# A change to a kernel

A Trainium2 kernel in raw Bass. Each change is traced through the code before it is run; then its result is given, and at the end why.

## The inputs

From the reference program:

~~~python
kernel_name = 'mk_flamingo_gated_d2_seqx_r4_4aa9a5'
~~~

The reference program's inputs, by name, type and shape:

~~~text
x: float32 [16, 256, 256]
ctx_768: float32 [16, 256, 192]
mask_BxS2_bk0: bool [16, 256]
g_xattn: float32 [2]
g_ffn: float32 [2]
L0_xattn_ln_x_g: float32 [192]
L0_xattn_ln_x_b: float32 [192]
L0_xattn_ln_l_g: float32 [256]
L0_xattn_ln_l_b: float32 [256]
L0_xattn_qn_g: float32 [64]
L0_xattn_kn_g: float32 [64]
L0_xattn_Wq: float32 [256, 256]
L0_xattn_Wkv: float32 [512, 192]
L0_xattn_Wlkv: float32 [512, 256]
L0_xattn_Wo: float32 [256, 256]
L0_xattn_bo: float32 [256]
L0_ffn_Wg: float32 [8, 256]
L0_ffn_W1: float32 [8, 352, 256]
L0_ffn_W2: float32 [8, 352, 256]
L0_ffn_W3: float32 [8, 256, 352]
L0_ffn_Ws1: float32 [352, 256]
L0_ffn_Ws2: float32 [352, 256]
L0_ffn_Ws3: float32 [256, 352]
L1_xattn_Wq: float32 [256, 256]
L1_xattn_bq: float32 [256]
L1_xattn_Wk: float32 [192, 256]
L1_xattn_bk: float32 [256]
L1_xattn_Wv: float32 [192, 256]
L1_xattn_bv: float32 [256]
L1_ffn_w_red: float32 [256, 16]
L1_ffn_wg: float32 [8, 16]
L1_ffn_W1: float32 [8, 256, 512]
L1_ffn_b1: float32 [8, 512]
L1_ffn_W2: float32 [8, 512, 256]
L1_ffn_b2: float32 [8, 256]
~~~

## The kernel

This version passes the check below. Parts that the changes do not touch are left out, as marked.

~~~python
import itertools
import numpy as np
import concourse.bass as bass
from concourse import mybir
from contextlib import ExitStack
F32 = mybir.dt.float32
F16 = mybir.dt.float16
I32 = mybir.dt.int32
U8 = mybir.dt.uint8
ALU = mybir.AluOpType
ACT = mybir.ActivationFunctionType
AX = mybir.AxisListType
ds = bass.ds
P = 128
B, S, C = 16, 256, 256
DC = 192
H, D = 4, 64
T = S // P
# ... lines 19 to 36 left out
EARLY1, HEAD1, FULL_FROM = 16, 15, B - 5
# ... lines 38 to 40 left out
class Chain:
    def __init__(self, eng, sem, base=0):
        self.eng, self.sem, self.base, self.n = eng, sem, base, 0
    def link(self, ins):
        self.mark(ins)
        self.wait()
    def mark(self, ins):
        self.n += 1
        ins.then_inc(self.sem, 1)
    def wait(self):
        self.eng.wait_ge(self.sem, self.base + self.n)
# ... lines 52 to 58 left out
def program(nc, a, out):
    root = ExitStack()
    with root:
        def sb(name, shape, dt=F32, ctx=root):
            return ctx.enter_context(nc.sbuf_tensor(name, shape, dt))
        def sem(name, ctx=root):
            return ctx.enter_context(nc.semaphore(name))
        def dram(name, shape, dt=F32):
# ... lines 67 to 71 left out
        g["XR"] = sb("residual", [P, NT, C])
# ... lines 73 to 78 left out
        g["mhalf"] = sb("minus_half", [P, 32])
        g["epst"] = sb("eps_tile", [P, 4])
# ... lines 81 to 104 left out
def on_left(nc, ctx):
    return lambda name, shape, dt=F32: ctx.enter_context(nc.sbuf_tensor(name, shape, dt))
def on_right(nc, ctx):
    return lambda name, shape, dt=F32: ctx.enter_context(nc.sbuf_tensor(name, shape, dt, side="right"))
def phase_constants(nc, a, g):
    with ExitStack() as c:
        sem = lambda n: phase_semaphore(nc, g, n)
        filled, chosen, gates_in, gates_done = sem("c_filled"), sem("c_chosen"), sem("c_gates_in"), sem("c_gates_done")
        graw = c.enter_context(nc.sbuf_tensor("gates_raw", [P, 4], F32))
        with nc.Block() as block:
# ... lines 115 to 123 left out
            def _(v):
                v.memset(g["ones"][:], 1.0)
                v.memset(g["mhalf"][:], -0.5)
                v.memset(g["epst"][:], EPS)
# ... lines 128 to 139 left out
            def _(pool):
                pool.memset(g["ident"][:], 0.0).then_inc(chosen, 1)
                pool.memset(g["triu"][:], 1.0).then_inc(chosen, 1)
                pool.wait_ge(chosen, 2)
# ... lines 144 to 147 left out
class Weights:
# ... lines 149 to 170 left out
    def high(self, act, j, q):
        loads = 1 + len(self.second[q])
        act.wait_ge(self.landed[q], (j - q) * (8 * loads) + 16 * loads)
        act.sem_inc(self.g["carried_a"], 1)
        for stage, rows, width, high, _, at in self.pieces(j, q):
            ins = act.activation(high[0:rows, ds(at, width)], stage, ACT.Copy, scale=WSCALE)
        ins.then_inc(self.high_done, 1)
    def low(self, v, j, q):
        v.wait_ge(self.high_done, j + 1)
        for stage, rows, width, high, low, at in self.pieces(j, q):
            ins = v.scalar_tensor_tensor(low[0:rows, ds(at, width)], stage, WSCALE, high[0:rows, ds(at, width)], ALU.mult, ALU.subtract)
        ins.then_inc(self.low_done, 1)
class NextWeights:
# ... lines 184 to 196 left out
    def load(self, eng, i, q):
        if not isinstance(i, int) or i >= 4:
            eng.wait_ge(self.low_done, i - 2)
            eng.sem_inc(self.g["carried_a"], 1)
# ... lines 201 to 205 left out
    def high(self, act, i, q):
        high, _, at = self.place(i, q)
        act.wait_ge(self.landed[q], (i - q) * 4 + 16)
        act.sem_inc(self.g["carried_a"], 1)
        act.activation(high[:, ds(at, C)], self.stage[q][:], ACT.Copy, scale=WSCALE).then_inc(self.high_done, 1)
    def low(self, v, i, q):
        high, low, at = self.place(i, q)
        v.wait_ge(self.high_done, i + 1)
        v.scalar_tensor_tensor(low[:, ds(at, C)], self.stage[q][:], WSCALE, high[:, ds(at, C)], ALU.mult, ALU.subtract).then_inc(self.low_done, 1)
def count(value):
    return max(value, 0) if isinstance(value, int) else value
def within(i, n):
    return not isinstance(i, int) or 0 <= i < n
def over_batches(eng, first, step, last=B - 3, peeled=4, stop=B + 2):
# ... lines 220 to 227 left out
class Route:
    def __init__(self, nc, g, take, tag, K, SL, PR, RUN, rows, wg):
        self.nc, self.g, self.K, self.SL, self.PR, self.RUN, self.rows, self.wg = nc, g, K, SL, PR, RUN, rows, wg
        sb = lambda n, s, d=F32: take(f"{tag}_{n}", s, d)
        sem = lambda n: phase_semaphore(nc, g, f"{tag}_{n}")
        self.mv = sb("mean_var", [P, T, 2])
        self.st = sb("stats", [P, T, 6])
        self.rstd = sb("rstd", [P, T])
# ... lines 236 to 249 left out
        self.zrow = [sb(f"z_halves{p}", [P, T, rows.shape[1]]) for p in range(2)]
        halves = lambda p: [self.zrow[p][:, t, 0:C].bitcast(F16) for t in range(T)]
        self.zhalf = [halves(p) for p in range(2)]
        self.zT = sb("z_cols", [P, KC, S])
        self.stats_ready = sem("stats_ready")
        self.rstd_ready = sem("rstd_ready")
        self.z_ready = sem("z_ready")
        self.z_turned = sem("z_turned")
        self.z_high, self.z_low = sem("z_high"), sem("z_low")
# ... lines 259 to 271 left out
        self.stored = [sem(f"stored{p}") for p in range(2)]
        self.step = sem("route_step")
        self.stat_step = sem("route_stat_step")
        self.pool_step = sem("route_pool_step")
        self.steps = 27 if K == 2 else 19
        self.chosen_steps = 15 if K == 2 else 9
    def pool_rstd(self, pool, n):
        ch = Chain(pool, self.pool_step, n * 2)
        pool.wait_ge(self.stats_ready, n + 1)
        ch.link(pool.tensor_tensor(self.rstd[:], self.mv[:, :, 1], self.g["epst"][:, 0:T], ALU.add))
        ch.mark(pool.tensor_tensor(self.rstd[:], self.rstd[:], self.g["mhalf"][:, 0:T], ALU.pow))
        ch.wait()
        pool.sem_inc(self.rstd_ready, 1)
    def vector_stats(self, v, n, x):
        ch = Chain(v, self.stat_step, n * T)
        v.sem_inc(self.g["carried_v"], 1)
        for t in range(T):
            ch.mark(v.bn_stats(self.st[:, t, :], x[:, t, :]))
        ch.wait()
        v.sem_inc(self.g["carried_v"], 1)
        for t in range(T):
            ins = v.bn_aggr(self.mv[:, t, :], self.st[:, t, :])
        ins.then_inc(self.stats_ready, 1)
    def vector_z(self, v, n, x):
        v.wait_ge(self.rstd_ready, n + 1)
        v.wait_ge(self.z_turned, count(n))
        v.wait_ge(self.z_low, count(n))
        for t in range(T):
            ins = v.tensor_scalar(self.z[:, t, :], x[:, t, :], self.mv[:, t, 0:1], self.rstd[:, t:t + 1], ALU.subtract, ALU.mult)
        ins.then_inc(self.z_ready, 1)
    def act_z_high(self, act, n, p, shared):
# ... lines 303 to 306 left out
        for t in range(T):
            ins = act.activation(self.zhalf[p][t][:, 0:C], self.z[:, t, :], ACT.Copy)
        ins.then_inc(self.z_high, 1)
    def pool_z_low(self, pool, n, p):
# ... lines 311 to 316 stand in the diff
        for k in range(KC):
            for t in range(T):
                ins = pe.transpose(bank[:, k, t * P:(t + 1) * P], self.z[:, t, k * P:(k + 1) * P], self.g["ident"][:])
# ... lines 320 to 341 left out
    def vector_choose(self, v, n, p, logits, beside=None):
        ch = Chain(v, self.step, n * self.steps)
        bc = lambda x: x.unsqueeze(2).to_broadcast([P, T, E])
        def link(ins):
            ch.mark(ins)
            if beside:
                beside(ch.n - 1)
            ch.wait()
        v.wait_ge(self.logits_ready, n + 1)
        link(v.tensor_copy(self.L[:], logits))
        v.sem_inc(self.logits_copied, 1)
        src = self.L
        for k in range(self.K):
# ... lines 355 to 359 left out
            if k == 0 and self.K == 2:
                link(v.scalar_tensor_tensor(self.work[:], self.oh[0][:], -BIG, self.L[:], ALU.mult, ALU.add))
                src = self.work
        if self.K == 2:
            ch.link(v.tensor_tensor(self.A[:], self.oh[0][:], self.oh[1][:], ALU.add))
        else:
            link(v.tensor_copy(self.A[:], self.oh[0][:]))
        v.sem_inc(self.assigned_ready, 1)
        ch.mark(v.tensor_tensor(self.d[:, :, 0:E], self.L[:], bc(self.m[0][:]), ALU.subtract))
        ch.mark(v.tensor_tensor(self.d[:, :, E], self.m[self.K - 1][:], self.m[0][:], ALU.subtract))
        ch.wait()
        v.sem_inc(self.shifted_ready, 1)
        assert ch.n == self.chosen_steps, ch.n
    def vector_slots(self, v, n, p, prefix, beside=None):
        ch = Chain(v, self.step, n * self.steps)
        ch.n = self.chosen_steps
        links = itertools.count()
        def link(ins):
            ch.mark(ins)
            if beside:
                beside(next(links))
            ch.wait()
        v.wait_ge(self.exp_ready, n + 1)
        link(v.tensor_reduce(self.sum[:], self.ex[:, :, 0:E], AX.X, ALU.add))
        link(v.reciprocal(self.sum[:], self.sum[:]))
        if self.K == 1:
            v.wait_ge(self.z_high, n + 1)
            ch.mark(v.tensor_scalar(self.zrow[p][:, :, SCALE], self.sum[:], self.g["gate"][:, 3:4], 1.0 / WSCALE, ALU.mult, ALU.mult))
            ch.mark(v.tensor_copy(self.zrow[p][:, :, NUMBER], self.number[:]))
            ch.mark(v.tensor_scalar(self.number[:], self.number[:], float(S), None, ALU.add))
# ... lines 390 to 393 left out
        link(v.tensor_tensor(self.pos[:], prefix[:, 0:T, :], self.RUN[:].unsqueeze(1).to_broadcast([P, T, E]), ALU.add))
        ch.mark(v.tensor_tensor(self.RUN[:], self.RUN[:], prefix[:, T, :], ALU.add))
        for k in range(self.K):
            link(v.tensor_tensor(self.eq[:], self.oh[k][:], self.pos[:], ALU.mult))
            if k == 0:
                v.sem_inc(self.prefix_read, 1)
            link(v.tensor_reduce(self.slf[:, :, k], self.eq[:], AX.X, ALU.add))
# ... lines 401 to 403 left out
        v.sem_inc(self.idx_ready, 1)
        assert ch.n == self.steps, ch.n
    def act_tokens(self, act, n, p):
        act.wait_ge(self.scattered[p], count((n - p) * (8 * T)))
        act.wait_ge(self.stats_ready, n + 1)
        act.sem_inc(self.g["carried_a"], 1)
        act.activation(self.zrow[p][:, :, TOKEN:TOKEN + C], self.g["XR"][:, ds(n * T, T), :], ACT.Copy).then_inc(self.tokens_copied, 1)
    def pool_scatter(self, pool, n, p):
        if self.K == 1:
            pool.wait_ge(self.tokens_copied, n + 1)
        pool.wait_ge(self.z_low, n + 1)
        pool.wait_ge(self.idx_ready, n + 1)
        pool.sem_inc(self.g["carried"], 1)
# ... lines 417 to 425 left out
class Table:
    def __init__(self, nc, g, layer, space, name, tiles=None, at=0, full=False, rest_of=None):
# ... lines 428 to 435 left out
        def take(*shape, dt=F32):
            size = int(np.prod(shape))
            z = next(z for z, (x, at) in enumerate(left) if at + size <= x.shape[1])
# ... lines 439 to 441 left out
            return x.rearrange("p (a b) -> p a b", b=shape[-1]) if len(shape) == 2 else x
        self.after, self.part, self.more = take(self.routed, E1), take(self.routed, E1), take(E, NT)
        self.tiota, self.tf, self.jiota, self.jf = take(tiles, dt=I32), take(tiles), take(NT, dt=I32), take(NT)
        self.cnt, self.scan, self.before, self.base, self.steps = take(E), take(E1), take(E1), take(E1), take(E1)
# ... lines 446 to 461 left out
    def vector_link(self, v, i):
        RUN, g, tiles, routed, E1 = self.RUN, self.g, self.tiles, self.routed, self.E1
        tf, jf, cnt, more, scan, before, base, steps = self.tf, self.jf, self.cnt, self.more, self.scan, self.before, self.base, self.steps
        after, part, row, ex = self.after, self.part, self.row, self.ex
# ... lines 466 to 468 left out
        if i == 0:
            self.chain = Chain(v, self.step)
        ch = self.chain
        ch.wait()
        if i == 0:
            if self.full:
                ch.mark(v.scalar_tensor_tensor(cnt, RUN[:], float(1 - P), self.start, ALU.add, ALU.subtract))
            else:
                ch.mark(v.tensor_copy(self.runi, RUN[:]))
                ch.mark(tt(cnt, RUN[:], self.start, ALU.subtract))
        elif i == 1:
            v.sem_inc(self.run_ready, 1)
            v.wait_ge(self.numbered, 6)
            ch.mark(tt(more, cnt.unsqueeze(2).to_broadcast([P, E, NT]), jf.unsqueeze(1).to_broadcast([P, E, NT]), ALU.is_gt))
        elif i == 2:
            ch.mark(v.tensor_reduce(before[:, 1:E1], more, AX.X, ALU.add))
        elif i == 3:
            ch.mark(tt(scan[:, 1:E1], before[:, 1:E1], before[:, 0:E], ALU.add))
        elif i == 4:
            ch.mark(tt(before[:, 2:E1], scan[:, 2:E1], scan[:, 0:E - 1], ALU.add))
        elif i == 5:
            ch.mark(tt(before[:, 5:E1], before[:, 5:E1], before[:, 1:5], ALU.add))
        elif i == 6:
            ch.mark(v.scalar_tensor_tensor(base, before, -float(P), base, ALU.mult, ALU.add))
            if self.full:
                ch.mark(v.tensor_scalar(self.taken, before, float(tiles), float(P), ALU.min, ALU.mult))
        elif i == 7:
            ch.mark(v.tensor_copy(steps[:, 0:1], base[:, 0:1]))
            ch.mark(tt(steps[:, 1:E1], base[:, 1:E1], base[:, 0:E], ALU.subtract))
            if self.full:
                ch.mark(tt(self.next_start, self.taken[:, 1:E1], self.taken[:, 0:E], ALU.subtract))
        elif i == 8:
            ch.mark(tt(after, tf[:, 0:routed].unsqueeze(2).to_broadcast(full), before.unsqueeze(1).to_broadcast(full), ALU.is_ge))
            if self.full:
                ch.mark(tt(self.next_start, self.next_start, self.start, ALU.add))
        elif i == 9:
            ch.mark(tt(part, after, steps.unsqueeze(1).to_broadcast(full), ALU.mult))
            ch.mark(v.tensor_reduce(ex[:, first:tiles], after[:, :, 1 - self.layer0:E], AX.X, ALU.add))
# ... lines 507 to 518 left out
        else:
            v.sem_inc(self.ready, 1)
# ... lines 521 to 524 left out
    def pad(self, eng, experts):
        eng.wait_ge(self.run_ready, 1)
        for e in experts:
            r = eng.value_load(self.runi[0:1, e:e + 1], min_val=e * REG, max_val=e * REG + NTOK)
            eng.dma_start(self.rows[ds(r, P), :], self.g["padding"][:, 0:self.rows.shape[1]]).then_inc(self.padded, 16)
    def finish(self, eng):
        eng.wait_ge(self.padded, 16 * E)
def phase_layer0(nc, a, g, l1):
    NS1 = DC - P
    with ExitStack() as c:
        attention = ExitStack()
        attention_right = on_right(nc, attention)
        sb = lambda n, s, d=F32: attention_right(f"a0_{n}", s, d)
# ... lines 538 to 543 left out
        rt = Route(nc, g, attention_right, "r0", 2, g["SL0"], g["PR0"], g["RUN0"], g["z0"], wg)
# ... lines 545 to 558 left out
        st, mv, r1, r2 = sb("stats", [P, 4, 6]), sb("mean_var", [P, 4, 2]), sb("rstd", [P, 4]), sb("rstd2", [P, 2])
# ... lines 560 to 584 left out
        last = B - 1
        consts_in, consts_ready, const_step = sem("consts_in"), sem("consts_ready"), sem("const_step")
        landed = [sem(f"landed{p}") for p in range(2)]
        s1_stats, s1_rstd, s1_norm, s1_turned, s1_cols = (sem(f"s1_{x}") for x in ("stats", "rstd", "norm", "turned", "cols"))
# ... lines 589 to 607 left out
        with nc.Block() as block:
            @block.sync
            def _(sp):
                def load(m, p):
                    sp.wait_ge(landed[p], count((m - p) * 16))
                    sp.dma_start(g["XR"][:, ds(m * T, T), :], a["x"][ds(m * S, S), :].rearrange("(t p) c -> p t c", p=P)).then_inc(landed[p], 16)
                    sp.wait_ge(s1_norm, count(m - 1))
                    sp.dma_start(cin[p][:], a["ctx"][ds(m * S, S), :].rearrange("(t p) c -> p t c", p=P)).then_inc(landed[p], 16)
                def store(m, p):
                    sp.wait_ge(rt.z_low, m + 1)
# ... lines 618 to 651 left out
            def _(pool):
                def rstd(m):
                    ch = Chain(pool, p1, m * P1)
                    pool.wait_ge(s1_stats, m + 1)
                    ch.link(pool.tensor_tensor(r1[:], mv[:, :, 1], g["epst"][:], ALU.add))
                    ch.link(pool.tensor_tensor(r1[:], r1[:], g["mhalf"][:, 0:4], ALU.pow))
                    ch.link(pool.tensor_tensor(r2[:], mv[:, 0:T, 1], r1[:, 0:T], ALU.mult))
                    ch.link(pool.tensor_tensor(r2[:], r2[:], r1[:, 0:T], ALU.mult))
                    ch.link(pool.tensor_tensor(r2[:], r2[:], g["epst"][:, 0:T], ALU.add))
                    ch.link(pool.tensor_tensor(r2[:], r2[:], g["mhalf"][:, 0:T], ALU.pow))
                    ch.link(pool.tensor_tensor(r1[:, 0:T], r1[:, 0:T], r2[:], ALU.mult))
                    pool.sem_inc(s1_rstd, 1)
                    assert ch.n == P1, ch.n
# ... lines 665 to 669 left out
                def q_scales(m):
                    pool.wait_ge(s1_qn, count(m))
                    pool.wait_ge(s1_ssq, m + 1)
                    pool.tensor_tensor(rq[:], ss[:, 0:8], g["mhalf"][:, 0:8], ALU.pow).then_inc(s1_rq, 1)
                def k_scales(m, p):
                    pool.wait_ge(exps, count(16 * (m - 1)))
                    pool.wait_ge(s1_ss, m + 1)
                    pool.tensor_tensor(rr[p][:], ss[:, 8:24], g["mhalf"][:, 0:16], ALU.pow).then_inc(s1_rr, 1)
# ... lines 678 to 697 left out
            def _(act):
# ... lines 699 to 735 left out
                def exps_of(m, p, i):
# ... lines 737 to 741 left out
                    act.sem_inc(g["carried_a"], 1)
# ... lines 743 to 751 left out
                def step(n, q):
                    core, front, tail = within(n, B), within(n + 1, B), within(n - 1, B)
# ... lines 754 to 789 left out
                    if isinstance(n, int) and n == -1:
                        act.wait_ge(consts_ready, 1)
# ... lines 792 to 816 left out
            def _(v):
                def split_weights():
                    for i, (w, halved) in enumerate(split):
                        v.wait_ge(w_high, i + 1)
                        v.scalar_tensor_tensor(halved[1], w, WSCALE, halved[0], ALU.mult, ALU.subtract).then_inc(w_low, 1)
                def constants():
# ... lines 823 to 838 left out
                    v.sem_inc(consts_ready, 3)
                chains = {}
                def pre_stats(m, p, i):
                    if i == 0:
                        chains["front"] = Chain(v, d0, m * D0)
                        v.wait_ge(landed[p], (m - p) * 16 + 32)
                        v.sem_inc(g["carried_v"], 1)
# ... lines 846 to 850 left out
                def pre_mean_var(m):
                    chains["front"].wait()
                    v.sem_inc(g["carried_v"], 1)
# ... lines 854 to 856 left out
                def pre_norm(m, p, i):
                    if i == 0:
                        v.wait_ge(s1_turned, count(2 * m))
                        v.wait_ge(s1_rstd, m + 1)
                        v.sem_inc(g["carried_v"], 1)
                    if i < 2:
                        v.tensor_scalar(cn[:, i, :], cin[p][:, i, :], mv[:, 2 + i, 0:1], r1[:, 2 + i:3 + i], ALU.subtract, ALU.mult)
                    else:
                        ins = v.tensor_scalar(xn[:, i - 2, :], XRTile(g["XR"], m)[:, i - 2, :], mv[:, i - 2, 0:1], r1[:, i - 2:i - 1], ALU.subtract, ALU.mult)
                        if i == 3:
                            ins.then_inc(s1_norm, 1)
                def front_lat_low(m):
                    v.wait_ge(s1_high, 2 * m + 1)
                    v.tensor_tensor(lTs[1][:], lT[:], lTs[0][:], ALU.subtract).then_inc(s1_low, 1)
                def front_ctx_low(m):
                    v.wait_ge(s1_high, 2 * m + 2)
                    v.tensor_tensor(cTs[1][:, 0, :], cT[:, 0, :], cTs[0][:, 0, :], ALU.subtract)
                    v.tensor_tensor(cTs[0][NS1:P, 1, :], cT[0:NS1, 1, :], cTs[0][0:NS1, 1, :], ALU.subtract).then_inc(s1_low, 1)
                def front_k_low(m, p, i):
                    v.wait_ge(freed_act, 3 * m + 2 + i)
                    v.tensor_tensor(kTs[p][1][:, i, :], kT[:, i, :], kTs[p][0][:, i, :], ALU.subtract).then_inc(k_low, 1)
                def front_q_low(m, p):
                    v.wait_ge(s1_qT, m + 1)
                    v.scalar_tensor_tensor(qTs[p][1][:].rearrange("p k s -> p (k s)"), RB[1][:], gqk[:, 0:1],
                                           qTs[p][0][:].rearrange("p k s -> p (k s)"), ALU.mult, ALU.subtract).then_inc(q_low, 1)
                def tail_o_low(m):
                    v.wait_ge(s2_cols, m + 1)
                    v.tensor_tensor(onTs[1][:].rearrange("p k s -> p (k s)"), TA[:], onTs[0][:].rearrange("p k s -> p (k s)"), ALU.subtract).then_inc(o_low, 1)
                def front_squares(m, p):
# ... lines 886 to 892 left out
                    v.sem_inc(s1_ssq, 1)
# ... lines 894 to 896 left out
                def front_sums(m):
# ... lines 898 to 900 left out
                    v.sem_inc(s1_ss, 1)
# ... lines 902 to 913 left out
                def tail_on(m):
                    chains["tail"].wait()
# ... lines 916 to 920 left out
                def tail_x1(m):
# ... lines 922 to 925 left out
                    v.sem_inc(s2_read, 1)
# ... lines 927 to 929 left out
                def step(n, q):
                    front, tail = within(n + 1, B), within(n - 1, B)
# ... lines 932 to 1004 left out
                v.sem_inc(next_weights.low_done, 1)
# ... lines 1006 to 1041 left out
            def _(pe):
# ... lines 1043 to 1120 left out
                def products(m, p, i):
                    pair, jt = divmod(i, 4)
                    if i == 0:
                        pe.wait_ge(freed_dve, 2 * m + 2)
                        pe.wait_ge(s2_on, count(m))
                    pe.wait_ge(exps, 16 * m + 2 * i + 2)
                    for x in range(2):
                        h = 2 * pair + x
                        for t in range(T):
                            ins = pe.matmul(O[t][:, h * (D + 1):(h + 1) * (D + 1)], pm[x][:, jt, t * P:(t + 1) * P], va[p][:, jt, h, :],
                                            start=i + x == 0, stop=i + x == 8)
                    ins.then_inc(pv, 1)
# ... lines 1133 to 1148 left out
                def step(n, q):
                    core, front, tail = within(n, B), within(n + 1, B), within(n - 1, B)
                    m, f = n - 1, n + 1
                    if isinstance(n, int) and n == 0:
                        pe.wait_ge(consts_ready, 2)
# ... lines 1154 to 1244 left out
class XRTile:
    def __init__(self, xr, n):
        self.xr, self.n = xr, n
    def __getitem__(self, k):
        _, t, _ = k
        return self.xr[:, ds(self.n * T + t, 1), :].rearrange("p o c -> p (o c)")
def pad_dummies(sp, g, rows, dummy, done):
    for d in range(E):
        sp.dma_start(rows[dummy + d * P:dummy + (d + 1) * P, :], g["padding"][:, 0:rows.shape[1]]).then_inc(done, 16)
# ... lines 1254 to 1306 left out
class Experts:
    def __init__(self, nc, g, take, layer, out, firsts, turned, results, next_weights):
# ... lines 1309 to 1319 left out
        self.rows = self.zd.shape[0]
        sb = lambda n, s, d=F32: take(f"e{layer}_{n}", s, d)
# ... lines 1322 to 1348 left out
    def sp_step(self, sp, s, q):
        i, p = s + 3, (q + 3) % self.NZ
        if within(i, self.tiles):
            if self.layer == 0 and isinstance(i, int) and i < NT:
# ... lines 1353 to 1360 left out
    def pool_step(self, pool, s, q):
        i, y = s - 1, (q - 1) % self.NY
        if within(i, self.tiles):
            pool.wait_ge(self.b2_scaled, i + 1)
            pool.tensor_tensor(self.yb[y][:], self.yb[y][:], self.tokens[y][:, 0:C], ALU.add).then_inc(self.offset_ready, 1)
        i, p = s - 3, (q - 3) % self.NY
        if within(i, self.tiles):
            pool.wait_ge(self.y_out, i + 1)
            pool.sem_inc(self.g["carried"], 1)
# ... lines 1370 to 1406 left out
    def act_step(self, act, experts, s, q, filling):
        layer, F, g = self.layer, self.F, self.g
        i, p = s - 3, (q + 1) % 2
        if within(i, self.tiles) and layer == 0:
            act.wait_ge(self.y_out, i + 1)
            act.sem_inc(g["carried_a"], 1)
# ... lines 1413 to 1416 left out
        if within(i, self.tiles) and layer == 1:
            r = act.value_load(g["tabrow"][0:1, ds(i, 1)], min_val=0, max_val=self.rows - P)
            act.wait_ge(self.y_out, count(i - self.NZ + 1))
            act.sem_inc(g["carried_a"], 1)
# ... lines 1421 to 1451 left out
    def vector_step(self, v, experts, s, q, filling):
        layer, F, g = self.layer, self.F, self.g
        i, p = s, q % 2
        if within(i, self.tiles) and layer == 1:
# ... lines 1456 to 1458 left out
            v.scalar_tensor_tensor(self.act_out[:], self.GU[p][0][:, 0:F], 1.0 / WSCALE, g["b1"][:, ds(e * F, F)], ALU.mult, ALU.add).then_inc(self.biased, 1)
# ... lines 1460 to 1462 left out
        if within(i, self.tiles) and layer == 1:
# ... lines 1464 to 1468 left out
            v.scalar_tensor_tensor(self.ys[y][:], self.Y[(q + 1) % 2], token[:, SCALE - TOKEN:SCALE - TOKEN + 1], self.yb[y][:], ALU.mult, ALU.add).then_inc(self.y_out, 1)
# ... lines 1470 to 1475 left out
        if within(i, self.tiles):
            v.wait_ge(self.y_done, count(i - 1))
            v.wait_ge(self.hhigh, i + 1)
            v.tensor_tensor(self.hl[p][:].rearrange("p k s -> p (k s)"), self.HT[p % self.NH][:, 0:self.HW],
                            self.hh[p][:].rearrange("p k s -> p (k s)"), ALU.subtract).then_inc(self.hlow, 1)
# ... lines 1481 to 1484 left out
def phase_layer1(nc, a, g, out):
    with ExitStack() as c:
        sb = lambda n, s, d=F32: c.enter_context(nc.sbuf_tensor(f"a1_{n}", s, d))
# ... lines 1488 to 1492 left out
        numbers = sb("first_numbers", [P, T], I32)
        ONES = DC - P
# ... lines 1495 to 1501 stand in the diff
        qT = [sb(f"q_cols{p}", [P, KC, S]) for p in range(2)]
        vt = [sb(f"v_tokens{p}", [P, T, C]) for p in range(2)]
        nmax, esum, rs = sb("minus_max", [P, T]), sb("exp_sum", [P, T]), sb("exp_rsum", [P, T])
        pm, pT = sb("probs", [P, T, S]), sb("prob_cols", [P, T, S])
        BT, BC = pb("turn"), pb("turn_ctx")
# ... lines 1507 to 1512 stand in the diff
        with ExitStack() as front_only:
            before_tiles = on_left(nc, front_only)
# ... lines 1515 to 1518 left out
        last = B - 1
        consts_in, biases_in, consts_ready, cstep, wg_turned, wg_norms = (sem(x) for x in ("consts_in", "biases_in", "consts_ready", "cstep", "wg_turned", "wg_norms"))
        landed_y, landed_c = [sem(f"landed_y{p}") for p in range(2)], [sem(f"landed_ctx{p}") for p in range(2)]
        gathered = [sem(f"gathered{p}") for p in range(2)]
        s1_x2, s1_stats, s1_rstd, s1_norm, s1_turned, s1_cols = (sem(f"s1_{x}") for x in ("x2", "stats", "rstd", "norm", "turned", "cols"))
        proj_ready, freed_act, v_tokens, ones_ready = sem("proj_ready"), sem("proj_freed_act"), sem("v_tokens"), sem("ones_ready")
        numbered, joined, joint_ready = sem("numbered"), sem("joined"), sem("joint_ready")
# ... lines 1526 to 1536 left out
        def full_rows_written(eng):
            for p in range(2):
                eng.wait_ge(rt.scattered[p], len(range(p, FULL_FROM + 1, 2)) * T * 16)
        with nc.Block() as block:
            @block.sync
            def _(sp):
# ... lines 1543 to 1548 left out
                def step(n, q):
                    if within(n + 4, B):
                        load_y(n + 4, q)
                    if isinstance(n, int) and n == -4:
                        for dst, src in loads:
                            sp.dma_start(dst, src).then_inc(consts_in, 16)
                    if isinstance(n, int) and n == 2:
                        pad_dummies(sp, g, g["z1"], DUMMY1, dummies_padded)
                    if isinstance(n, int) and n == 0:
# ... lines 1558 to 1579 left out
            def _(pool):
                pool.iota(numbers[:], pattern=[[P, T]], base=0, channel_multiplier=1).then_inc(numbered, 1)
                def fetch(n, p):
                    pool.wait_ge(s1_x2, count(n - 1))
# ... lines 1584 to 1613 stand in the diff
                    ex.pool_step(pool, s, q)
                def tile(s):
                    tile_step(s, s % 4, False)
                rt.pool_rstd(pool, last - 1)
                rt.pool_rstd(pool, last)
                rt.pool_scatter(pool, last - 2, 1)
                rt.pool_z_low(pool, last - 1, 0)
                tile(1)
                tile(2)
                rt.pool_scatter(pool, last - 1, 0)
                rt.pool_z_low(pool, last, 1)
# ... lines 1625 to 1630 left out
            def _(act):
                act.wait_ge(consts_in, n_consts)
                def joint_weights():
                    act.wait_ge(joined, 1)
                    act.activation(wqk[:].rearrange("p k d -> p (k d)"), WB[:, 0:KC * (DC + 1)], ACT.Copy).then_inc(joint_ready, 1)
                    act.wait_ge(joined, 2)
# ... lines 1637 to 1667 left out
                def step(n, q):
                    core, front, tail = within(n, B), within(n + 1, B), within(n - 1, B)
                    if isinstance(n, int) and n == -1:
# ... lines 1671 to 1673 left out
                    if core:
# ... lines 1675 to 1677 left out
                    if core:
# ... lines 1679 to 1683 left out
                    if tail:
# ... lines 1685 to 1719 left out
            def _(v):
                for x in cT:
                    v.memset(x[ONES:ONES + 1, 1, :], 1.0).then_inc(ones_ready, 1)
                chains = {}
                def router_norms():
# ... lines 1725 to 1727 left out
                    ch = Chain(v, cstep)
                    ch.link(v.tensor_tensor(wsq[:], wg1[:], wg1[:], ALU.mult))
                    ch.link(v.tensor_reduce(wnorm[:], wsq[:], AX.X, ALU.add))
# ... lines 1731 to 1743 stand in the diff
                logits, prefix = R[:, 0:T * E].rearrange("p (t e) -> p t e", t=T), R[:, 128:128 + (T + 1) * E].rearrange("p (t e) -> p t e", t=T + 1)
                def x2_step(m, p, i):
                    xr = g["XR"][:, ds(m * T, T), :]
                    if i == 0:
                        chains["x2"] = Chain(v, d1, m * D1)
                        v.wait_ge(landed_y[p], (m - p) * 8 + 16)
                        v.wait_ge(gathered[p], (m - p) * 32 + 64)
                    ch, (k, t) = chains["x2"], divmod(i, T)
                    if i in (2, 4, 5):
                        ch.wait()
                    if i < 4:
                        ch.mark(v.scalar_tensor_tensor(ysh[p][:, t, :], yk[p][:, k, t, :], g["PR0"][:, m * T + t, k:k + 1], ysh[p][:, t, :], ALU.mult, ALU.add))
                    elif i == 4:
                        ch.mark(v.scalar_tensor_tensor(xr, ysh[p][:], g["gate"][:, 2:3], xr, ALU.mult, ALU.add))
                    else:
                        if i == 5:
                            v.sem_inc(s1_x2, 1)
                        ch.mark(v.bn_stats(st[:, i - 5, :], XRTile(g["XR"], m)[:, i - 5, :]))
                def x2_mean_var():
                    ch = chains["x2"]
                    ch.wait()
                    v.sem_inc(g["carried_v"], 1)
                    for t in range(T):
                        ins = v.bn_aggr(mv[:, t, :], st[:, t, :])
                    ins.then_inc(s1_stats, 1)
                    assert ch.n == D1, ch.n
                def pre_norm(m):
                    v.wait_ge(s1_turned, count(m))
                    v.wait_ge(s1_rstd, m + 1)
                    x = XRTile(g["XR"], m)
                    for t in range(T):
                        ins = v.tensor_scalar(xn[:, t, :], x[:, t, :], mv[:, t, 0:1], r1[:, t:t + 1], ALU.subtract, ALU.mult)
                    ins.then_inc(s1_norm, 1)
# ... lines 1777 to 1780 left out
                def scales(n, i):
                    if i == 0:
                        chains["core"] = Chain(v, d2, n * D2)
                        v.wait_ge(expd, n + 1)
                        chains["core"].mark(v.reciprocal(rs[:], esum[:]))
                    else:
                        chains["core"].wait()
                        chains["core"].mark(v.tensor_scalar(rs[:], rs[:], g["gate"][:, 1:2], None, ALU.mult))
                def x3(m):
                    ch = chains["core"]
                    ch.wait()
                    v.wait_ge(pv, m + 1)
                    xr = XRTile(g["XR"], m)
                    for t in range(T):
                        ch.mark(v.scalar_tensor_tensor(xr[:, t, :], O[:, t * C:(t + 1) * C], rs[:, t:t + 1], xr[:, t, :], ALU.mult, ALU.add))
                    ch.wait()
                    assert ch.n == D2, ch.n
                def step(n, q):
                    core, front, tail = within(n, B), within(n + 1, B), within(n - 1, B)
# ... lines 1800 to 1812 stand in the diff
                        if core and i < 2:
# ... lines 1814 to 1819 stand in the diff
                        rt.vector_choose(v, n - 2, q, logits, beside_choice)
                    else:
# ... lines 1822 to 1850 stand in the diff
                run = tile_runner(lambda s, q, filling: ex.vector_step(v, experts, s, q, filling), experts)
                def tile(s):
                    run(s, s % 4, False)
# ... lines 1854 to 1861 left out
                def beside_last(i):
                    if i == 3:
                        tile(5)
# ... lines 1865 to 1870 stand in the diff
                scales(last, 0)
                scales(last, 1)
                x3(last)
                rt.vector_stats(v, last, XRTile(g["XR"], last))
# ... lines 1875 to 1878 left out
                rt.vector_z(v, last, XRTile(g["XR"], last))
# ... lines 1880 to 1890 left out
            def _(pe):
# ... lines 1892 to 1894 left out
                def join_weights():
                    for k in range(KC):
                        for h in range(KC):
                            ins = pe.matmul(WB[:, k * (DC + 1):(k + 1) * (DC + 1)], wq[:, h, k * P:(k + 1) * P], wk[:, h, :], start=h == 0, stop=h == KC - 1)
                    ins.then_inc(joined, 1)
                    for k, (o, w) in enumerate(D_CHUNKS):
# ... lines 1901 to 1914 stand in the diff
                    for k in range(KC):
                        for t in range(T):
                            pe.transpose(BT[:, k * S + t * P:k * S + (t + 1) * P], xn[:, t, k * P:(k + 1) * P], ident[:])
# ... lines 1918 to 1948 left out
                def products(n, p):
                    pe.wait_ge(v_tokens, n + 1)
                    pe.wait_ge(p_cols, n + 1)
                    for t in range(T):
                        for j in range(T):
                            ins = pe.matmul(O[:, t * C:(t + 1) * C], pT[:, j, t * P:(t + 1) * P], vt[p][:, j, :], start=j == 0, stop=j == T - 1)
                    ins.then_inc(pv, 1)
                def step(n, q):
                    core, front, tail = within(n, B), within(n + 1, B), within(n - 1, B)
                    m = n - 1
                    if isinstance(n, int) and n == -1:
                        join_weights()
                    if core:
                        score(n, q)
# ... lines 1963 to 1970 stand in the diff
                    if front:
                        project_q(n + 1)
                    if core:
                        turn_probs(n)
                    if front:
# ... lines 1976 to 1986 stand in the diff
                tile_step = lambda s, q, filling: ex.pe_step(pe, experts, s, q)
                run = tile_runner(tile_step, experts)
# ... lines 1989 to 1999 left out
                products(last, 1)
# ... lines 2001 to 2041 left out
def kernel(**inputs):
# ... lines 2043 to 2046 left out
    for name, array in lay_out(inputs).items():
        array = np.ascontiguousarray(array)
        arrays[f"in_{name}"] = array
        args[name] = nc.dram_tensor(f"in_{name}", array.shape, mybir.dt.from_np(array.dtype), kind="ExternalInput").ap()
# ... lines 2051 to 2054 left out
~~~

## The check

Each version is built for the chip and then run in the instruction-level simulator with its race detector on. The run must end, and the outputs must be finite and agree with the reference within bounds. A version can fail by a data race, a semaphore race, a deadlock, NaN or inf, wrong values, a read of memory that it has not written, or a refusal by the build. The simulator fills memory that was never written with NaN and refuses most reads of bytes that still belong to an earlier tile.

## Change 1, to the kernel above

~~~diff
--- before.py
+++ after.py
@@ -311,6 +311,11 @@
         pool.wait_ge(self.z_high, n + 1)
         for t in range(T):
             ins = pool.tensor_tensor(self.zhalf[p][t][:, C:2 * C], self.z[:, t, :], self.zhalf[p][t][:, 0:C], ALU.subtract)
+        ins.then_inc(self.z_low, 1)
+    def vector_z_low(self, v, n, p):
+        v.wait_ge(self.z_high, n + 1)
+        for t in range(T):
+            ins = v.tensor_tensor(self.zhalf[p][t][:, C:2 * C], self.z[:, t, :], self.zhalf[p][t][:, 0:C], ALU.subtract)
         ins.then_inc(self.z_low, 1)
     def pe_turn(self, pe, n, bank):
         pe.wait_ge(self.z_ready, n + 1)
@@ -1495,7 +1500,8 @@
         D_CHUNKS = [(0, P), (P, ONES + 1)]
         w_red, wg1, wgn, wg = sb("w_red", [16, C]), sb("wg1", [E, 16]), sb("wg_norm", [16, E]), sb("wg_joint", [P, KC, E])
         wsq, wnorm = sb("wg_squares", [E, 16]), sb("wg_norms", [E, 1])
-        st, mv, r1 = sb("stats", [P, T, 6]), sb("mean_var", [P, T, 2]), sb("rstd", [P, T])
+        st, both_mv, both_rstd = sb("stats", [P, T, 6]), sb("both_mean_var", [P, 2 * T, 2]), sb("both_rstd", [P, 2 * T])
+        mv, r1 = both_mv[:, 0:T, :], both_rstd[:, 0:T]
         xn = sb("x_norm", [P, T, C])
         lT = sb("x_cols", [P, KC, S])
         cT = [sb(f"ctx_cols{p}", [P, 2, S]) for p in range(2)]
@@ -1507,6 +1513,7 @@
         PJ, WB = pb("proj"), pb("joint")
         SC, PT, O, R = pb("scores"), pb("prob_turn"), pb("out"), pb("route")
         rt = Route(nc, g, on_left(nc, c), "r1", 1, None, None, g["RUN1"], g["z1"], wg)
+        rt.mv, rt.rstd = both_mv[:, T:2 * T, :], both_rstd[:, T:2 * T]
         full_table = Table(nc, g, 1, [sb("full_table_space", [P, 1024])[:]], "t1_full", tiles=EARLY1, full=True)
         table = Table(nc, g, 1, [sb("table_space", [P, 1280])[:]], "t1", tiles=ROUTED1 - EARLY1, at=EARLY1, rest_of=full_table)
         dummies_padded = sem("dummies_padded")
@@ -1584,30 +1591,37 @@
                     for k in range(2):
                         for t in range(T):
                             gather(pool, g["SL0"][:, n * T + t, k:k + 1], g["y0"], yk[p][:, k, t, :], gathered[p])
-                def rstd(m):
+                def rstd(m, n):
                     ch = Chain(pool, p1, m * P1)
                     pool.wait_ge(s1_stats, m + 1)
-                    ch.link(pool.tensor_tensor(r1[:], mv[:, :, 1], g["epst"][:, 0:T], ALU.add))
-                    ch.link(pool.tensor_tensor(r1[:], r1[:], g["mhalf"][:, 0:T], ALU.pow))
+                    variances, rstds = mv, r1
+                    if n >= 0:
+                        pool.wait_ge(rt.stats_ready, n + 1)
+                        variances, rstds = both_mv, both_rstd[:]
+                    width = rstds.shape[1]
+                    ch.link(pool.tensor_tensor(rstds, variances[:, :, 1], g["epst"][:, 0:width], ALU.add))
+                    ch.link(pool.tensor_tensor(rstds, rstds, g["mhalf"][:, 0:width], ALU.pow))
                     pool.sem_inc(s1_rstd, 1)
+                    if n >= 0:
+                        pool.sem_inc(rt.rstd_ready, 1)
                     assert ch.n == P1
                 def step(n, q):
-                    if within(n - 1, B):
+                    if within(n + 2, B):
+                        rstd(n + 2, n - 1)
+                    elif within(n - 1, B):
                         rt.pool_rstd(pool, n - 1)
-                    if within(n + 3, B):
-                        fetch(n + 3, 1 - q)
-                    if isinstance(n, int) and n == -2:
+                    if n == -1:
                         pool.wait_ge(wg_norms, 1)
                         pool.tensor_tensor(wnorm[:], wnorm[:], g["mhalf"][0:E, 0:1], ALU.pow).then_inc(wg_norms, 1)
-                    if within(n + 2, B):
-                        rstd(n + 2)
-                    if isinstance(n, int) and n == FULL_FROM + 1:
+                    if n == FULL_FROM + 1:
                         full_table.pool_iotas(pool)
                         table.pool_iotas(pool)
+                    if within(n + 4, B) and n >= -2:
+                        fetch(n + 4, q)
                     if within(n - 2, B):
                         rt.pool_scatter(pool, n - 2, q)
-                    if within(n - 1, B):
-                        rt.pool_z_low(pool, n - 1, 1 - q)
+                fetch(0, 0)
+                fetch(1, 1)
                 for n in range(-4, last):
                     step(n, n % 2)
                 def tile_step(s, q, filling):
@@ -1731,13 +1745,15 @@
                     ch.link(v.tensor_scalar(wnorm[:], wnorm[:], 1e-8, None, ALU.max))
                     v.sem_inc(wg_norms, 1)
                     return ch
-                def router_joint(ch):
+                def router_scaled(ch):
                     v.wait_ge(wg_norms, 2)
                     ch.link(v.tensor_scalar(wg1[:], wg1[:], wnorm[:, 0:1], None, ALU.mult))
                     v.sem_inc(consts_ready, 1)
+                def router_cols(ch):
                     v.wait_ge(wg_turned, 1)
                     ch.link(v.tensor_copy(wgn[:], R[0:16, 0:E]))
                     v.sem_inc(consts_ready, 1)
+                def router_joint(ch):
                     v.wait_ge(wg_turned, 2)
                     ch.link(v.tensor_copy(wg[:].rearrange("p k e -> p (k e)"), R[:, 16:16 + KC * E]))
                     v.sem_inc(consts_ready, 1)
@@ -1800,13 +1816,13 @@
                     m = n - 1
                     front, chosen = within(n + 2, B), within(n - 2, B)
                     tabled = n == FULL_FROM + 3
+                    if n == 2:
+                        router_joint(chains["router"])
                     def beside_choice(i):
                         if front and i < 2:
                             x2_step(n + 2, q, i)
-                        elif tail and i == 2:
-                            rt.vector_z(v, m, XRTile(g["XR"], m))
-                        elif front and i > 2:
-                            x2_step(n + 2, q, i - 1)
+                        elif front and i > 1:
+                            x2_step(n + 2, q, i)
                         if tabled:
                             full_table.vector_link(v, i)
                     def beside_slots(i):
@@ -1814,6 +1830,8 @@
                             scales(n, i)
                         if tabled:
                             full_table.vector_link(v, 7 + i)
+                    if chosen:
+                        rt.vector_z_low(v, n - 2, q)
                     if core:
                         maxima(n)
                     if chosen:
@@ -1822,29 +1840,32 @@
                         for i in range(7):
                             beside_choice(i)
                     if front:
-                        x2_step(n + 2, q, 6)
                         x2_mean_var()
                     if chosen:
                         rt.vector_slots(v, n - 2, q, prefix, beside_slots)
                     elif core:
                         scales(n, 0)
                         scales(n, 1)
+                    if tail:
+                        rt.vector_z(v, m, XRTile(g["XR"], m))
                     if n == FULL_FROM + 2:
                         full_table.vector_numbers(v)
                     if tabled:
                         for i in range(12, Table.LINKS):
                             full_table.vector_link(v, i)
                         table.vector_numbers(v)
+                    if front:
+                        pre_norm(n + 2)
                     if core:
                         x3(n)
-                    if front:
-                        pre_norm(n + 2)
                     if core:
                         rt.vector_stats(v, n, XRTile(g["XR"], n))
                     if isinstance(n, int) and n == -3:
                         chains["router"] = router_norms()
-                    if isinstance(n, int) and n == -2:
-                        router_joint(chains["router"])
+                    if n == -1:
+                        router_scaled(chains["router"])
+                    if n == 1:
+                        router_cols(chains["router"])
                 for n in range(-4, last):
                     step(n, n % 2)
                 experts = ex.experts_on(v)
@@ -1865,6 +1886,7 @@
                 def beside_table(i):
                     if i in (4, 9):
                         tile(8 + i // 9)
+                rt.vector_z_low(v, last - 2, 1)
                 maxima(last)
                 rt.vector_z(v, last - 1, XRTile(g["XR"], last - 1))
                 rt.vector_choose(v, last - 2, 1, logits, beside_early)
@@ -1901,14 +1923,14 @@
                         for h in range(KC):
                             ins = pe.matmul(PJ[0:w, k:k + 1], wk[:, h, o:o + w], bq[:, h:h + 1], start=h == 0, stop=h == KC - 1)
                     ins.then_inc(joined, 1)
-                def router():
+                def router_turn():
                     pe.wait_ge(consts_ready, 1)
                     pe.transpose(R[0:16, 0:E], wg1[:], ident[0:E, 0:E]).then_inc(wg_turned, 1)
+                def router_join():
                     pe.wait_ge(consts_ready, 2)
                     for k in range(KC):
                         ins = pe.matmul(R[:, 16 + k * E:16 + (k + 1) * E], w_red[:, k * P:(k + 1) * P], wgn[:], start=True, stop=True)
                     ins.then_inc(wg_turned, 1)
-                    pe.wait_ge(consts_ready, 3)
                 def turn(m, p):
                     pe.wait_ge(s1_norm, m + 1)
                     pe.wait_ge(v_tokens, count(m))
@@ -1963,8 +1985,9 @@
                     if front:
                         turn(n + 1, 1 - q)
                     if isinstance(n, int) and n == -1:
-                        router()
                         pe.wait_ge(joint_ready, 2)
+                    if isinstance(n, int) and n == 2:
+                        pe.wait_ge(consts_ready, 3)
                     if within(n - 2, B):
                         pe.wait_ge(rt.idx_ready, count(n - 2))
                         rt.pe_logits(pe, n - 2, logits)
@@ -1976,11 +1999,15 @@
                         project_v(n + 1, 1 - q)
                     if within(n - 2, B):
                         rt.pe_prefix(pe, n - 2, prefix)
+                    if core:
+                        products(n, q)
                     if tail:
                         pe.wait_ge(p_cols, count(min(n + 1, B) if isinstance(n, int) else n + 1))
                         rt.pe_turn(pe, m, PT[:].rearrange("p (k s) -> p k s", k=KC))
-                    if core:
-                        products(n, q)
+                    if isinstance(n, int) and n == 0:
+                        router_turn()
+                    if isinstance(n, int) and n == 1:
+                        router_join()
                 logits, prefix = R[:, 0:T * E].rearrange("p (t e) -> p t e", t=T), R[:, 128:128 + (T + 1) * E].rearrange("p (t e) -> p t e", t=T + 1)
                 over_batches(pe, -1, step, stop=last)
                 experts = ex.experts_on(pe)
~~~

### Trace

1. The hunks in order:
- Route gains `vector_z_low`, the VectorE twin of `pool_z_low`. It touches `zhalf`, `z`, `z_high`, `z_low`.
- Layer 1 statistics become `both_mv` [P, 4, 2] and `both_rstd` [P, 4], with T = 2. `mv, r1` are the first halves.
- `rt.mv, rt.rstd` are rebound to the second halves.
- Pool `rstd(m, n)` does both batches in one chain on `p1`. `step` calls it, or `rt.pool_rstd` as `elif`. Fetches move, two go before the loop, and `pool_z_low` leaves the loop.
- The router set-up is split into `router_scaled`, `router_cols` and `router_joint`.
- VectorE `step`: `x2_step` indices, `vector_z` later, `pre_norm` before `x3`, `vector_z_low` added, router parts at n = -1, 1, 2.
- The drain gains `rt.vector_z_low(v, last - 2, 1)`.
- PE: `router` is split into `router_turn` (n = 0) and `router_join` (n = 1). The wait on `consts_ready` 3 moves to n = 2, and `products` goes ahead of `pe_turn`.

2. `vector_z_low`: does anything still signal `z_low` exactly once per batch? VectorE does batches 0 to 12 in the loop (n = 2 to 14), then `last - 2` = 13 in the drain. Pool keeps `pool_z_low(pool, last - 1, 0)` and `(last, 1)`, batches 14 and 15. That makes 16, in order. Within a step, `vector_z_low(n - 2)` precedes `vector_z(n - 1)`, which waits `z_low` >= n - 1, the count just made. Operands are SBUF, and the F16 minus F32 form is the one Pool used. `z_high` >= n + 1 covers the ScalarE half. The guard on the old scatter of `zhalf` is in the left-out lines of `act_z_high`.

3. New names: `mv` is `both_mv[:, 0:T, :]`, and `pre_norm` indexes it as before. `r1` has shape [P, 2]. In `rstd`, the short case gives width 2 and the long case width 4. `epst` is [P, 4] and `mhalf` [P, 32], so both slices fit. In the long case `bn_aggr` has written both halves, by `s1_stats` >= m + 1 and `rt.stats_ready` >= n + 1.

4. Does the joint write of `both_rstd` overwrite a half still in use? At step n Pool waits `s1_stats` >= n + 3, raised by `x2_mean_var` of VectorE step n. Earlier on that queue stand `vector_z(n - 2)` and `pre_norm(n + 1)`, of step n - 1, which were the last readers of the old halves. The Trainium skill's PSUM page calls VectorE's queue strict FIFO. In the other direction, `vector_stats(n)` writes the second half of `both_mv` after `pre_norm(n + 2)`, whose `s1_rstd` wait covers Pool's read. That question closes.

5. Steps run for Pool with B = 16 and last = 15, `for n in range(-4, last)`, n = -4 to 14:
- n = -4, -3: `within(n + 2, B)` is false and so is `within(n - 1, B)`. Neither branch runs.
- n = -2, -1, 0: `rstd(0, -3)`, `rstd(1, -2)`, `rstd(2, -1)`, short form.
- n = 1: `rstd(3, 0)`, long form. It raises `s1_rstd` and `rt.rstd_ready`.
- n = 13: `rstd(15, 12)`, long form. `rt.rstd_ready` is then 13.
- n = 14: `within(16, 16)` is false and `within(13, 16)` true, so `rt.pool_rstd(pool, 13)`.

So batches 0 to 12 get their reciprocal deviation through `p1`, and batches 13, 14, 15 through `rt.pool_rstd`. Does `rt.pool_rstd` still find the semaphore value that it expects?

6. `pool_rstd` opens with `ch = Chain(pool, self.pool_step, n * 2)`. For n = 13 the base is 26. `ch.link` marks (`self.n` becomes 1, one `then_inc(self.sem, 1)`) and waits `self.eng.wait_ge(self.sem, self.base + self.n)`, that is `pool_step` >= 27. In the former code the calls for batches 0 to 12 had each added 2, giving 26, then 27 with this instruction. In the changed code `rstd` opens `Chain(pool, p1, m * P1)`, so those 26 increments land on `p1` instead, where they are that chain's own two per m. No `sem_inc` on `pool_step` is added in the hunk: the added ones are on `rt.rstd_ready` only.

7. Could another increment supply 26? `self.pool_step = sem("route_pool_step")` is per Route: layer 0's route has tag `r0`, this one `r1`. The printed users are the two chain calls in `pool_rstd`. Two per batch is exactly the base of `n * 2`, so the passing count leaves no room for another regular contributor. Lines 417 to 425 of `pool_scatter` are not printed, but nothing in the diff changes them. The value at step 14 is 0, and the first add makes it 1. The wait for 27 is on Pool's own queue, ahead of every later Pool instruction, so nothing later on Pool can raise it.

8. What hangs on it: VectorE's `vector_z(last - 2)` in step 14 waits `rstd_ready` >= 14, which stays at 13. `z_ready` for batch 13 is never raised, PE's `pe_turn(13)` waits for it, and the layer stops.

9. Does something fail earlier? Router path: VectorE step -3 raises `wg_norms` to 1. Pool step -1 takes `rstd(1, ...)` first, fed by `x2_mean_var` ahead of `router_scaled`, and raises it to 2. `router_scaled` then sets `consts_ready` to 1. PE n = 0 ends with `router_turn`, and VectorE step 1 ends with `router_cols` (2). PE n = 1 ends with `router_join`, and VectorE step 2 begins with `router_joint` (3), before PE's logits of batch 0. No cycle is seen.

10. Fetches: 0 and 1 before the loop, then `fetch(n + 4, q)` from n = -2 (batch 2) to n = 11 (batch 15). Each has its parity slot. `fetch(2)` waits `s1_x2` >= 1, raised in VectorE step -2. Closed.

11. `pre_norm(n + 2)` before `x3(n)`: it waits `s1_turned` >= n + 2, from PE's `turn(n + 1)` in PE step n, placed ahead of `products(n)`. At n = 1, `turn(2)` needs `pre_norm(2)` of VectorE step 0. Closed. `x2_step` indices 0 to 6 now all go through `beside_choice`. K = 1 has 9 chosen steps, 2 of them unlinked marks, which gives 7 links and so indices 0 to 6.

12. Weighing: reordered buffers, router hand-offs and fetch slots hold as far as printed. The missing increments of `pool_step` are certain on every schedule: `rt.pool_rstd(pool, 13)` waits for 27 where only 1 can arrive. The forecast is a hang near the end of layer 1's loop.

Verdict before the run: it deadlocks (chance of passing: 3 in 100).

### Result

The version deadlocked.

~~~text
DeadlockException: Deadlock detected!
simulate(): machine quiescent with 15 timeline(s) still parked — deadlock:
  Core 0: PL waits for an instruction of its own.
  The program has branches, so an instruction said to be still to come may never run.
  Core 0: PL is stuck at I-9838 (TensorTensor, kernel.py:282): r1_route_pool_step (Sem125) is 1 and must be >= 27. PL I-9838 (TensorTensor, kernel.py:282) would add 1, but PL is stuck at it; 4 more instructions would add to it.
  Core 0: ACT is stuck at I-10354 (Activation, kernel.py:329): r1_z_turned (Sem106) is 13 and must be >= 14. PE I-14010 (Matmult, kernel.py:324) would add 1, but comes 3 instructions after I-14007, where PE is stuck; 2 more instructions would add to it.
  Core 0: DVE is stuck at I-12737 (EventSemaphore, just before kernel.py:300): r1_rstd_ready (Sem104) is 13 and must be >= 14.
~~~

## Trying a fix

Steps 5 to 7 found this: PL's `r1_route_pool_step` is 1 where `rt.pool_rstd(pool, 13)` needs 27, base 26 plus 1. The joint `rstd` must supply two counts per routed batch; ACT's and DVE's missing fourteenth counts follow from that wait.

~~~diff
--- before.py
+++ after.py
@@ -1604,4 +1604,5 @@
                     pool.sem_inc(s1_rstd, 1)
                     if n >= 0:
+                        pool.sem_inc(rt.pool_step, 2)
                         pool.sem_inc(rt.rstd_ready, 1)
                     assert ch.n == P1
~~~

Thirteen long forms, for batches 0 to 12, now add 26, so the waits of batches 13, 14 and 15 become 27 to 32, each reached by Pool's own additions. Every added count stands on Pool's queue ahead of those waits, after the joint chain's last wait, so no semaphore race is expected. The drain has not run yet: its mix of VectorE and Pool `z_low` counts and left-out lines could hide a second fault. Chance of passing: 83 in 100.

The patched version passed the check.

The run confirms that two counts per joint batch let the three separate `rt.pool_rstd` calls pass, and that the drain holds no second fault that the check can see; the patched version was not run on a chip. The patch cures the fault: the counts stand behind the joint chain's completed waits. It gives up no part of the change and adds no wait. The base `n * 2` in `pool_rstd` is the other place to mend, but for this route alone, since `phase_layer0` builds a `Route` of the same class.

## Why change 1 failed

The rule that decides the case is in `Chain.wait`: a chain passes only when its semaphore has received as many counts as its base presumes, and a wait that is not met blocks its own queue. The code and the message support this. Before the change, `rt.pool_rstd` ran for each batch, so the base matched. A chip would be expected to hang too: the Trainium skill's page on debugging hangs lists unsatisfiable semaphore waits as a cause. That was not run.

The trace in hindsight. The forecast was right. Step 6 decided it, step 5 supplied the call order and step 7 the value that the message confirms. Step 8's stall of VectorE is confirmed as well. On recount, one detail is false and bears on nothing: step 2 speaks of an F16 minus F32 form, but the code subtracts the F16 `zhalf` from the F32 `z`, as `pool_z_low` did.

Step 2 left the old-scatter guard in `act_z_high`, and step 7 left part of `pool_scatter`, to left-out lines. Step 11's count of seven links also leans on left-out lines of `vector_choose`. The patched version keeps the reordered `x2_step`, fetches and router parts unchanged and passes, so these doubts are settled for the simulator only.

To carry over. When a change moves some iterations of a counted semaphore chain to another semaphore, recompute what each remaining call presumes, starting from the first iteration that still takes the old path: either its base must drop or the moved iterations must still supply their counts.
